# A change to a kernel

A Trainium2 kernel in raw Bass. Each change is traced through the code before it is run; then its result is given, and at the end why.

## The inputs

From the reference program:

~~~python
kernel_name = 'mk_recurrent_d1_jaxref_r4_1a1044'
_drawn_inputs = setup_inputs
def setup_inputs(seed: int=0):
    np.random.seed(seed)
    _w = jnp.asarray
    def _L0_attn_setup():
        import jax, jax.numpy as jnp
        import numpy as np
        BASE_THETA = 0.5
        K_DOP = 0.2
        K_NOR = 0.15
        K_SERO = 0.1
        DIM = 256
        key = jax.random.key(seed)
        ks = jax.random.split(key, 9)
        scale = 1.0 / np.sqrt(DIM)
        x = jax.random.normal(ks[0], (2, 512, DIM), dtype=jnp.float32)
        Wq = jax.random.normal(ks[1], (DIM, DIM), dtype=jnp.float32) * scale
        bq = jnp.zeros((DIM,), dtype=jnp.float32)
        Wk = jax.random.normal(ks[2], (DIM, DIM), dtype=jnp.float32) * scale
        bk = jnp.zeros((DIM,), dtype=jnp.float32)
        Wv = jax.random.normal(ks[3], (DIM, DIM), dtype=jnp.float32) * scale
        bv = jnp.zeros((DIM,), dtype=jnp.float32)
        Wo = jax.random.normal(ks[4], (DIM, DIM), dtype=jnp.float32) * scale
        bo = jnp.zeros((DIM,), dtype=jnp.float32)
        return {'x': x, 'Wq': Wq, 'bq': bq, 'Wk': Wk, 'bk': bk, 'Wv': Wv, 'bv': bv, 'Wo': Wo, 'bo': bo}
    _L0_attn_in = _L0_attn_setup()
    def _L0_ffn_setup():
        import jax, jax.numpy as jnp
        import numpy as np
        B, S, D, E, H = (4, 512, 256, 8, 1024)
        key = jax.random.key(seed)
        ks = jax.random.split(key, 7)
        scale_d = 1.0 / np.sqrt(D)
        scale_h = 1.0 / np.sqrt(H)
        return {'x': jax.random.normal(ks[0], (B, S, D), dtype=jnp.float32), 'Wr': jax.random.uniform(ks[1], (D, E), jnp.float32, -scale_d, scale_d), 'br': jnp.zeros((E,), jnp.float32), 'W1': jax.random.uniform(ks[2], (E, D, H), jnp.float32, -scale_d, scale_d), 'b1': jax.random.uniform(ks[3], (E, H), jnp.float32, -scale_d, scale_d), 'W2': jax.random.uniform(ks[4], (E, H, D), jnp.float32, -scale_h, scale_h), 'b2': jax.random.uniform(ks[5], (E, D), jnp.float32, -scale_h, scale_h)}
    _L0_ffn_in = _L0_ffn_setup()
    _d = {'L0_attn_x': _L0_attn_in['x'], 'L0_attn_Wq': _L0_attn_in['Wq'], 'L0_attn_bq': _L0_attn_in['bq'], 'L0_attn_Wk': _L0_attn_in['Wk'], 'L0_attn_bk': _L0_attn_in['bk'], 'L0_attn_Wv': _L0_attn_in['Wv'], 'L0_attn_bv': _L0_attn_in['bv'], 'L0_attn_Wo': _L0_attn_in['Wo'], 'L0_attn_bo': _L0_attn_in['bo'], 'L0_ffn_Wr': _L0_ffn_in['Wr'], 'L0_ffn_br': _L0_ffn_in['br'], 'L0_ffn_W1': _L0_ffn_in['W1'], 'L0_ffn_b1': _L0_ffn_in['b1'], 'L0_ffn_W2': _L0_ffn_in['W2'], 'L0_ffn_b2': _L0_ffn_in['b2']}
    _x0 = _d['L0_attn_x']
    _d['L0_attn_x'] = jax.random.normal(jax.random.fold_in(jax.random.key(seed), 1), (4, 1024, 256), dtype=_x0.dtype)
    del _x0
    return _d
def setup_inputs(seed=0):
    import zlib
    import numpy as np
    out = dict(_drawn_inputs(seed))
    spreads = {'L0_attn_bq': (0.0, 0.8),
     'L0_attn_bk': (0.0, 0.8),
     'L0_attn_bv': (0.0, 0.8),
     'L0_attn_bo': (0.0, 0.8),
     'L0_ffn_br': (0.0, 0.612)}
    factors = {'L0_attn_Wq': 4.104,
     'L0_attn_Wk': 3.927,
     'L0_attn_Wv': 3.808,
     'L0_attn_Wo': 3.193,
     'L0_ffn_Wr': 3.069,
     'L0_ffn_W1': 3.018,
     'L0_ffn_b1': 8.0,
     'L0_ffn_W2': 2.841,
     'L0_ffn_b2': 8.0}
    for name, (base, spread) in spreads.items():
        noise = np.random.default_rng([zlib.crc32(name.encode()), seed]).standard_normal(out[name].shape)
        drawn = base * np.exp(spread * noise) if base else spread * noise
        out[name] = jnp.asarray(drawn.astype(out[name].dtype))
    for name, factor in factors.items():
        out[name] = (out[name] * factor).astype(out[name].dtype)
    return out
~~~

## The kernel

This version passes the check below. Parts that the changes do not touch are left out, as marked.

~~~python
from contextlib import ExitStack
import concourse.bass as bass
from concourse import mybir
P = 128
F32 = mybir.dt.float32
F32R = mybir.dt.float32r
I32 = mybir.dt.int32
ALU = mybir.AluOpType
ACT = mybir.ActivationFunctionType
X = mybir.AxisListType.X
LN_EPS = 1e-5
BASE_THETA, K_SIGMOID, K_TANH, K_RELU = 0.5, 0.2, 0.15, 0.1
def block_attention_moe(nc, x, Wq, bq, Wk, bk, Wv, bv, Wo, bo, Wr, br, W1, b1, W2, b2, out):
    B, S, D = x.shape
    E, _, H = W1.shape
    DC = D // P
    HC = H // P
    TPB = S // P
    NT = B * TPB
    MAX_TILES = NT + E - 1
    HALF = S // 2
    AHEAD = 2
    TABLE = MAX_TILES + AHEAD
    SM = E + 2
    VW = D + 2
# ... lines 26 to 28 left out
    REGION = (NT + 1) * P
    sorted_x = nc.dram_tensor("sorted_x", (E * REGION, D), F32, kind="Internal").ap()
    sorted_g = nc.dram_tensor("sorted_g", (MAX_TILES * P, D), F32, kind="Internal").ap()
    with ExitStack() as ctx:
        def sb(name, shape, dt=F32):
            return ctx.enter_context(nc.sbuf_tensor(name, shape, dt))
        def sem(name):
            return ctx.enter_context(nc.semaphore(name))
        ps = ctx.enter_context(nc.psum_tensor("ps", [P, 8, 512], F32))
        ident = sb("ident", [P, P])
        before = sb("before", [P, P])
# ... lines 40 to 44 left out
        BQ, BK, BV = 0, DC, 2 * DC
# ... lines 46 to 64 left out
        slot_g = sb("slot_g", [P, NT], I32)
        first_tile = sb("first_tile", [P, E + 1], I32)
        last_tile = sb("last_tile", [P, E], I32)
        zero_row = sb("zero_row", [P, E], I32)
# ... lines 69 to 74 left out
        const_pe, const_act, const_dve = sem("const_pe"), sem("const_act"), sem("const_dve")
        zeros_ready, filled, tail_filled = sem("zeros_ready"), sem("filled"), sem("tail_filled")
        passed = sem("passed")
        var_ready, std_ready, ln_step = sem("var_ready"), sem("std_ready"), sem("ln_step")
        xn_ready, xn_kept = sem("xn_ready"), sem("xn_kept")
        lnT_done, lnT_hi, lnT_lo = sem("lnT_done"), sem("lnT_hi"), sem("lnT_lo")
        logits_done, sort_step = sem("logits_done"), sem("sort_step")
        onehot_ready, ranks_done = sem("onehot_ready"), sem("ranks_done")
        carry_ready, counts_done = sem("carry_ready"), sem("counts_done")
        slots_ready, tables_ready, slot_g_ready = sem("slots_ready"), sem("tables_ready"), sem("slot_g_ready")
        scattered = sem("scattered")
        w1_in, w2_in, b1_in, b1_ready = sem("w1_in"), sem("w2_in"), sem("b1_in"), sem("b1_ready")
        w1_split, w2_split = sem("w1_split"), sem("w2_split")
        row_in, rowT_done, rowT_hi, rowT_ready = (sem("row_in"), sem("rowT_done"), sem("rowT_hi"),
                                                  sem("rowT_ready"))
        hid_done, hid_biased, gelu_done = sem("hid_done"), sem("hid_biased"), sem("gelu_done")
        hidT_done, hidT_hi0, hidT_hi1, hidT_ready = (sem("hidT_done"), sem("hidT_hi0"), sem("hidT_hi1"),
                                                     sem("hidT_ready"))
        y_done, y_biased, y_tanh, g_ready, g_stored = (sem("y_done"), sem("y_biased"),
                                                       sem("y_tanh"), sem("g_ready"),
                                                       sem("g_stored"))
        cur_in = sem("cur_in")
        prep_done, prep_hi, prep_ready = sem("prep_done"), sem("prep_hi"), sem("prep_ready")
        c_ready = sem("c_ready")
        scores_done, tanhs_done, acts_done = sem("scores_done"), sem("tanhs_done"), sem("acts_done")
# ... lines 100 to 129 left out
        after = sb("after", [P, E, TABLE])
# ... lines 131 to 133 left out
        with ExitStack() as experts:
            def ex(name, shape, dt=F32):
                return experts.enter_context(nc.sbuf_tensor(name, shape, dt))
# ... lines 137 to 163 left out
        S_BANK, PT_BANK, O_BANK = 0, 4, 6
        HID_BANK, HT_BANK, ROW_BANK, Y_BANK = 0, 2, 4, 5
        JT, JU, JV = 4, 4, TPB // 2
        JOBS = JT + JU + JV
        JV0, JV1 = range(JT + JU, JT + JU + JV // 2), range(JT + JU + JV // 2, JOBS)
        def prep_ps(q):
            if q < JT + JU:
                return ps[:, S_BANK + q % 4, :]
            return ps[:, PT_BANK + q - (JT + JU), :]
        KA = K_SIGMOID / 2
        KT, KR = K_TANH / KA, K_RELU / KA
        def wait_apart(engine, semaphore, value):
            engine.wait_ge(semaphore, value)
            engine.sem_inc(passed, 1)
        @block.sync
        def _(sp):
# ... lines 180 to 187 left out
            with sp.Fori(0, E) as e:
                z = sp.value_load(zero_row[0:1, bass.ds(e, 1)], min_val=0, max_val=E * REGION - P)
                sp.dma_start(sorted_x[bass.ds(z, P), :], zeros[:, :]).then_inc(filled, 16)
            sp.wait_ge(filled, 16 * E)
            sp.wait_ge(scattered, 16 * NT)
            def load_row(t):
                start = sp.value_load(tile_row[0:1, bass.ds(t, 1)], min_val=0, max_val=E * REGION - P)
                sp.dma_start(row[:, :], sorted_x[bass.ds(start, P), :]).then_inc(row_in, 16)
            load_row(0)
            sp.dma_start(sorted_g[NT * P:, :].rearrange("(i p) d -> p i d", p=P),
                         zeros[:, :].rearrange("p (a d) -> p a d", a=1)
                         .to_broadcast([P, MAX_TILES - NT, D])).then_inc(tail_filled, 16)
            sp.wait_ge(rowT_done, 1)
            load_row(1)
# ... lines 202 to 206 left out
            def store_g(t):
                sp.wait_ge(g_ready, t + 1)
                sp.dma_start(sorted_g[bass.ds(t * P, P), :], g_sb[:, :]).then_inc(g_stored, 16)
            sp.wait_ge(rowT_done, 2)
            load_row(AHEAD)
# ... lines 212 to 219 left out
            def batch(b, last):
                if not last:
                    sp.wait_ge(prep_done, b * JOBS + JT)
                    sp.dma_start(xn_cur[:, :, :], xn_all[:, bass.ds(b * TPB + TPB, TPB), :]
                                 ).then_inc(cur_in, 16)
                for j in range(TPB):
                    sp.wait_ge(out_ready, b * TPB + j + 1)
                    sp.dma_start(out_rows[bass.ds(b * S + j * P, P), :], g_tile[:, j % 2, :]
                                 ).then_inc(out_sent[j % 2], 16)
                    if not (last and j + 2 >= TPB):
                        sp.dma_start(x_tile[:, j % 2, :], x_rows[bass.ds(b * S + (j + 2) * P, P), :]
                                     ).then_inc(xt_in[j % 2], 16)
            with sp.Fori(0, B - 1) as b:
                batch(b, False)
            batch(B - 1, True)
            for j in range(2):
                sp.wait_ge(out_sent[j], 16 * NT // 2)
        @block.gpsimd
        def _(pool):
            nc.gpsimd.memset(zeros[:, :], 0.0).then_inc(zeros_ready, 1)
            nc.gpsimd.memset(ident[:, :], 0.0).then_inc(pool_step, 1)
            nc.gpsimd.memset(before[:, :], 1.0).then_inc(pool_step, 1)
            pool.wait_ge(pool_step, 2)
            nc.gpsimd.affine_select(out=ident[:, :], in_=ident[:, :], compare_op=ALU.not_equal, fill=1.0,
                                    base=0, pattern=[[-1, P]], channel_multiplier=1).then_inc(masks_ready, 1)
            nc.gpsimd.affine_select(out=before[:, :], in_=before[:, :], compare_op=ALU.is_gt, fill=0.0,
                                    base=0, pattern=[[1, P]], channel_multiplier=-1).then_inc(masks_ready, 1)
            nc.gpsimd.iota(expert_id[:, :, :], pattern=[[1, E], [0, NT]], base=0, channel_multiplier=0,
                           allow_small_or_imprecise_dtypes=True).then_inc(masks_ready, 1)
            nc.gpsimd.iota(tile_id[:, :], pattern=[[1, TABLE]], base=0, channel_multiplier=0,
                           allow_small_or_imprecise_dtypes=True).then_inc(masks_ready, 1)
            def load_w1(e):
                pool.dma_start(w1_raw[:, :, :], W1[bass.ds(e, 1)].rearrange(
                    "a (c p) n -> p (a c) n", p=P)).then_inc(w1_in, 16)
            def load_w2(e):
                pool.dma_start(w2_raw[:, :, :], W2[bass.ds(e, 1)].rearrange(
                    "a (c p) n -> p (a c) n", p=P)).then_inc(w2_in, 16)
            def load_b1(e, par):
                pool.dma_start(b1_all[par][:, :], b1[bass.ds(e, 1), :].to_broadcast([P, H])).then_inc(b1_in, 16)
            def split(e, hi, lo, raw, landed, split_done):
                wait_apart(pool, landed, e * 16 + 16)
                nc.gpsimd.tensor_copy(hi[:, :, :], raw[:, :, :]).then_inc(split_done, 1)
                wait_apart(pool, split_done, e * 2 + 1)
                nc.gpsimd.tensor_tensor(lo[:, :, :], raw[:, :, :], hi[:, :, :].bitcast(F32), ALU.subtract
                                        ).then_inc(split_done, 1)
                wait_apart(pool, split_done, e * 2 + 2)
            def weights(e, par, free, more):
                if free:
                    tiles = pool.value_load(first_tile[0:1, bass.ds(e - 1, 1)], min_val=1, max_val=MAX_TILES)
                    wait_apart(pool, hid_biased, tiles * 2)
                load_b1(e, par)
                split(e, w1_hi[par], w1_lo[par], w1_raw, w1_in, w1_split)
                pool.wait_ge(b1_in, e * 16 + 16)
                pool.sem_inc(b1_ready, 1)
                if more:
                    load_w1(e + 1)
                if free:
                    wait_apart(pool, y_done, tiles)
                split(e, w2_hi[par], w2_lo[par], w2_raw, w2_in, w2_split)
                if more:
                    load_w2(e + 1)
            load_w1(0)
            load_w2(0)
            weights(0, 0, False, True)
            for b in range(B):
                pool.wait_ge(slots_ready, b + 1)
                pool.wait_ge(xn_kept, b + 1)
                for i in range(b * TPB, (b + 1) * TPB):
                    pool.indirect_dma_start(sorted_x, bass.IndirectOffsetOnAxis(ap=slot_i[:, i:i + 1], axis=0),
                                            xn_all[:, i, :], None).then_inc(scattered, 16)
            weights(1, 1, False, True)
            pool.wait_ge(tables_ready, 1)
            with pool.Fori(1, E // 2 - 1) as pair:
                for par in range(2):
                    weights(pair * 2 + par, par, True, True)
            for par in range(2):
                weights(E - 2 + par, par, True, par == 0)
            pool.sem_inc(w1_split, 2)
            pool.sem_inc(b1_ready, 1)
            total = pool.value_load(first_tile[0:1, E:E + 1], min_val=E, max_val=MAX_TILES)
            wait_apart(pool, g_stored, total * 16 + 16)
            pool.wait_ge(slot_g_ready, 1)
            def gather(n, par):
                nc.gpsimd.tensor_copy(slot_cur[:, par:par + 1], slot_g[:, bass.ds(n, 1)]).then_inc(slot_ready, 1)
                wait_apart(pool, slot_ready, n + 1)
                pool.indirect_dma_start(g_tile[:, par, :], None, sorted_g,
                                        bass.IndirectOffsetOnAxis(ap=slot_cur[:, par:par + 1], axis=0)
                                        ).then_inc(g_in[par], 16)
            for n in range(2):
                gather(n, n)
            pool.sem_inc(scaled, 2)
            def batch(b, last):
                for j in range(TPB):
# ... lines 313 to 315 left out
                    pool.wait_ge(g_in[par], turn * 16)
                    nc.gpsimd.tensor_tensor(g_tile[:, par, :], half_s[:, par, :], g_tile[:, par, :],
                                            ALU.mult).then_inc(scaled, 1)
                    pool.wait_ge(scaled, n + 3)
                    pool.wait_ge(xt_in[par], turn * 16)
                    nc.gpsimd.tensor_tensor(g_tile[:, par, :], g_tile[:, par, :], x_tile[:, par, :],
                                            ALU.add).then_inc(out_ready, 1)
                    if not (last and j + 2 >= TPB):
                        wait_apart(pool, out_sent[par], turn * 16)
                        gather(n + 2, par)
            with pool.Fori(0, B - 1) as b:
                batch(b, False)
            batch(B - 1, True)
        @block.scalar
        def _(act):
            for first, src in ((BQ, bq), (BK, bk), (BV, bv)):
                act.dma_start(bias_rows[first:first + DC, :], src.rearrange("(c p) -> c p", p=P)).then_inc(small_in, 16)
            act.dma_start(bo_row[:, :], bo.rearrange("(a d) -> a d", a=1)).then_inc(small_in, 16)
            act.dma_start(br_all[:, :], br.rearrange("(a e) -> a e", a=1).to_broadcast([P, E])).then_inc(small_in, 16)
            act.dma_start(small_w[:, :, 0:E], chunked(Wr)).then_inc(small_in, 16)
            for dst, src in ((wo_raw, Wo), (wk_raw, Wk), (wq_raw, Wq), (wv_raw, Wv)):
                act.dma_start(dst[:, :, 0:D], chunked(src)).then_inc(qkvo_in, 16)
            act.dma_start(b2_all[:, :], b2.rearrange("e (a d) -> a (e d)", a=1).to_broadcast([P, E * D])
                          ).then_inc(b2_in, 16)
            act.wait_ge(zeros_ready, 1)
            nc.scalar.activation(warm[:, 0:1], zeros[:, 0:1], ACT.Sqrt)
            act.wait_ge(const_pe, 3)
            for m in range(DC):
                nc.scalar.activation(M_hi[:, m, :], ps[:, 2 + m, 0:D], ACT.Copy)
            nc.scalar.activation(G_hi[:, :, :], ps[:, 5, :].rearrange("p (m d) -> p m d", m=DC), ACT.Copy
                                 ).then_inc(const_act, 1)
            def square_root(b):
                act.wait_ge(var_ready, b + 1)
                nc.scalar.activation(std[:, :], std[:, :], ACT.Sqrt).then_inc(std_ready, 1)
            def ln_batch(b, more):
                for q in range(4):
                    act.wait_ge(lnT_done, b * 4 + q + 1)
                    nc.scalar.activation(xnT_hi[:, q // 2, (q % 2) * HALF:(q % 2 + 1) * HALF], ps[:, q, :],
                                         ACT.Copy).then_inc(lnT_hi, 1)
                if more:
                    square_root(b + 1)
                nc.scalar.activation(xn_all[:, bass.ds(b * TPB, TPB), :], xn_cur[:, :, :], ACT.Copy
                                     ).then_inc(xn_kept, 1)
            square_root(0)
            with act.Fori(0, B - 1) as b:
                ln_batch(b, True)
            ln_batch(B - 1, False)
            def row_high(t):
                act.wait_ge(rowT_done, t + 1)
                nc.scalar.activation(rowT_h[:, :, :], ps[:, ROW_BANK, 0:D].rearrange("p (c n) -> p c n", c=DC),
                                     ACT.Copy).then_inc(rowT_hi, 1)
            def gelus(t):
                for h in range(2):
                    part = hid[:, h * HALF:(h + 1) * HALF]
                    act.wait_ge(hid_biased, t * 2 + h + 1)
                    nc.scalar.activation(part, part, ACT.Gelu).then_inc(gelu_done, 1)
            nc.scalar.activation(warm[:, 1:2], zeros[:, 0:1], ACT.Gelu)
            act.wait_ge(tables_ready, 1)
            row_high(0)
            gelus(0)
            row_high(1)
            total = act.value_load(first_tile[0:1, E:E + 1], min_val=E, max_val=MAX_TILES)
            with act.Fori(0, total) as t:
                act.wait_ge(hidT_done, t * 2 + 2)
                nc.scalar.activation(hidT_h[:, HC // 2:, :], ps[:, HT_BANK + 1, :].rearrange(
                    "p (c n) -> p c n", n=P), ACT.Copy).then_inc(hidT_hi1, 1)
                gelus(t + 1)
                row_high(t + AHEAD)
                act.wait_ge(y_biased, t + 1)
                nc.scalar.activation(y_t[:, :], y_sb[:, :], ACT.Tanh, scale=0.5).then_inc(y_tanh, 1)
            nc.scalar.activation(warm[:, 2:3], zeros[:, 0:1], ACT.Exp)
            def high(n_batch, jobs):
                for q in jobs:
                    act.wait_ge(prep_done, n_batch * JOBS + q + 1)
                    if q < JT:
                        nc.scalar.activation(xnT_hi[:, q // 2, (q % 2) * HALF:(q % 2 + 1) * HALF], prep_ps(q),
                                             ACT.Copy).then_inc(prep_hi, 1)
                    elif q < JT + JU:
                        m, h = divmod(q - JT, 2)
                        nc.scalar.activation(u_hi[:, m, h * HALF:(h + 1) * HALF], prep_ps(q), ACT.Identity,
                                             bias=r_col[:, m:m + 1]).then_inc(prep_hi, 1)
                    else:
                        i = 2 * (q - JT - JU)
                        nc.scalar.activation(v_hi[:, i:i + 2, 0:D], prep_ps(q).rearrange("p (i d) -> p i d", d=D),
                                             ACT.Copy).then_inc(prep_hi, 1)
            def tanhs(n, j, h):
                bank, cols = ps[:, S_BANK + 2 * (j % 2) + h, :], slice(h * HALF, (h + 1) * HALF)
                act.wait_ge(scores_done, n * 2 + h + 1)
                nc.scalar.activation(theta[:, j % 2, cols], bank, ACT.Tanh, bias=c_cur[:, 1, j:j + 1], scale=0.5)
                nc.scalar.activation(tanh_s[:, cols], bank, ACT.Tanh, bias=c_cur[:, 0, j:j + 1]
                                     ).then_inc(tanhs_done, 1)
            def relu(j, h):
                nc.scalar.activation(relu_s[:, h * HALF:(h + 1) * HALF], ps[:, S_BANK + 2 * (j % 2) + h, :], ACT.Relu,
                                     bias=c_cur[:, 0, j:j + 1], scale=KR).then_inc(acts_done, 1)
            def exps(n, j):
                act.wait_ge(theta_done, n + 1)
                for h in range(2):
                    part = theta[:, j % 2, h * HALF:(h + 1) * HALF]
                    nc.scalar.activation(part, part, ACT.Exp, bias=neg_max[:, j % 2, 1:2], scale=-1.0
                                         ).then_inc(exp_done, 1)
            assert KR == 1.0
            def acts(n, j):
                for h in range(2):
                    tanhs(n, j, h)
                    relu(j, h)
            def transposed_high(n, j):
                act.wait_ge(pT_done, n * 2 + 2)
                nc.scalar.activation(pT_hi[j % 2][:, TPB // 2:, :], ps[:, PT_BANK + 1, :].rearrange(
                    "p (c n) -> p c n", n=P), ACT.Copy).then_inc(pT_hi1, 1)
            def begin_batch(nb):
                act.wait_ge(c_ready, nb + 1)
                acts(nb * TPB, 0)
                high(nb, JV0)
                exps(nb * TPB, 0)
# ... lines 430 to 451 left out
        def _(pe):
            mm = nc.tensor.matmul
            def product(dst, a_hi, a_lo, b_hi, b_lo, first, last):
                mm(dst, a_hi, b_hi, start=first, stop=False)
                mm(dst, a_hi, b_lo, start=False, stop=False)
                return mm(dst, a_lo, b_hi, start=False, stop=last)
# ... lines 458 to 483 left out
            for ec in range(DC):
                mm(ps[:, 6, 0:D], bv_wide[:, ec, :], woT[:, ec, :], start=ec == 0, stop=False)
            mm(ps[:, 6, 0:D], ones[0:1, :], bo_row[:, :], start=False, stop=True).then_inc(const_pe, 1)
            pe.wait_ge(const_dve, 2)
            with pe.Fori(0, B) as b:
# ... lines 489 to 496 left out
                for i in range(TPB):
                    cols, dst = slice(i * P, (i + 1) * P), ps[:, 4, i * 2 * SM:(i + 1) * 2 * SM]
                    mm(dst, xnT_hi[:, 0, cols], R_parts[:, 0, :, :], start=True, stop=False)
                    for k in range(DC):
                        mm(dst[:, 0:SM], xnT_lo[:, k, cols], R_parts[:, k, 0, :], start=False, stop=False)
                    last = mm(dst, xnT_hi[:, 1, cols], R_parts[:, 1, :, :], start=False, stop=True)
                last.then_inc(logits_done, 1)
                ranks = ps[:, 5, 0:E * TPB]
                pe.wait_ge(onehot_ready, b + 1)
                mm(ranks, before[:, :], onehot[:, :, 1:], start=True, stop=False)
                mm(ranks, ones[:, :], running[:, :, 0:TPB], start=False, stop=True).then_inc(ranks_done, 1)
            pe.wait_ge(carry_ready, 1)
            mm(ps[:, 6, 0:E], ones[:, :], onehot[:, :, 0], start=True, stop=True).then_inc(counts_done, 1)
            def turn_row(t):
                pe.wait_ge(row_in, t * 16 + 16)
                for k in range(DC):
                    last = nc.tensor.transpose(ps[:, ROW_BANK, k * P:(k + 1) * P], row[:, k * P:(k + 1) * P],
                                               ident[:, :])
                last.then_inc(rowT_done, 1)
            def hidden(t, par):
                pe.wait_ge(rowT_ready, t + 1)
                for h in range(2):
                    for k in range(DC):
                        cols = slice(h * HALF, (h + 1) * HALF)
                        last = product(ps[:, HID_BANK + h, :], rowT_h[:, k, :], rowT_l[:, k, :],
                                       w1_hi[par][:, k, cols], w1_lo[par][:, k, cols], k == 0, k == DC - 1)
                    last.then_inc(hid_done, 1)
            def tile(t, par, next_par):
                for h in range(2):
                    pe.wait_ge(gelu_done, t * 2 + h + 1)
                    for i in range(h * 4, h * 4 + 4):
                        last = nc.tensor.transpose(ps[:, HT_BANK + h, (i % 4) * P:(i % 4 + 1) * P],
                                                   hid[:, i * P:(i + 1) * P], ident[:, :])
                    last.then_inc(hidT_done, 1)
                hidden(t + 1, next_par)
                turn_row(t + AHEAD)
                for i in range(HC):
                    if i % 4 == 0:
                        pe.wait_ge(hidT_ready, t * 2 + i // 4 + 1)
                    last = product(ps[:, Y_BANK, 0:D], hidT_h[:, i, :], hidT_l[:, i, :],
                                   w2_hi[par][:, i, :], w2_lo[par][:, i, :], i == 0, i == HC - 1)
                last.then_inc(y_done, 1)
            pe.wait_ge(tables_ready, 1)
            turn_row(0)
            pe.wait_ge(w1_split, 2)
            hidden(0, 0)
            turn_row(1)
            with pe.Fori(0, E // 2) as pair:
                for par in range(2):
                    e = pair * 2 + par
                    wait_apart(pe, w2_split, e * 2 + 2)
                    t0 = pe.value_load(first_tile[0:1, bass.ds(e, 1)], min_val=0, max_val=MAX_TILES - 1)
                    t1 = pe.value_load(last_tile[0:1, bass.ds(e, 1)], min_val=0, max_val=MAX_TILES - 1)
                    with pe.If(t0 < t1):
                        with pe.Fori(t0, t1) as t:
                            tile(t, par, par)
                    wait_apart(pe, w1_split, e * 2 + 4)
                    tile(t1, par, 1 - par)
            total = pe.value_load(first_tile[0:1, E:E + 1], min_val=E, max_val=MAX_TILES)
            wait_apart(pe, rowT_ready, total + AHEAD)
            def prepare(nb, jobs):
                for q in jobs:
                    bank = prep_ps(q)
                    if q < JT:
                        if q == 0:
                            pe.wait_ge(cur_in, nb * 16 + 16)
                        k, i0 = q // 2, (q % 2) * 4
                        for i in range(4):
                            last = nc.tensor.transpose(bank[:, i * P:(i + 1) * P],
                                                       xn_cur[:, i0 + i, k * P:(k + 1) * P], ident[:, :])
                    elif q < JT + JU:
                        if q == JT:
                            pe.wait_ge(prep_ready, nb * JOBS + JT)
                        m, h = divmod(q - JT, 2)
                        for k in range(DC):
                            rows, cols = slice(m * P, (m + 1) * P), slice(h * HALF, (h + 1) * HALF)
                            last = product(bank, M_hi[:, k, rows], M_lo[:, k, rows],
                                           xnT_hi[:, k, cols], xnT_lo[:, k, cols], k == 0, k == DC - 1)
                    else:
                        for i in range(2):
                            tile = 2 * (q - JT - JU) + i
                            cols = slice(tile * P, (tile + 1) * P)
                            for k in range(DC):
                                last = product(bank[:, i * D:(i + 1) * D], xnT_hi[:, k, cols], xnT_lo[:, k, cols],
                                               G_hi[:, k, :], G_lo[:, k, :], k == 0, k == DC - 1)
                    last.then_inc(prep_done, 1)
            def scores(n, j):
                for h in range(2):
                    for k in range(DC):
                        rows, cols = slice(j * P, (j + 1) * P), slice(h * HALF, (h + 1) * HALF)
                        last = product(ps[:, S_BANK + 2 * (j % 2) + h, :], u_hi[:, k, rows], u_lo[:, k, rows],
                                       xnT_hi[:, k, cols], xnT_lo[:, k, cols], k == 0, k == DC - 1)
                    last.then_inc(scores_done, 1)
            def transposes(n, j):
                for h in range(2):
                    pe.wait_ge(exp_done, n * 2 + h + 1)
                    for i in range(4):
                        last = nc.tensor.transpose(
                            ps[:, PT_BANK + h, i * P:(i + 1) * P],
                            theta[:, j % 2, h * HALF + i * P:h * HALF + (i + 1) * P], ident[:, :])
                    last.then_inc(pT_done, 1)
            def values(n, j):
                for i in range(TPB):
                    if i % 4 == 0:
                        pe.wait_ge(pT_ready, n * 2 + i // 4 + 1)
                    last = product(ps[:, O_BANK + j % 2, 0:VW], pT_hi[j % 2][:, i, :], pT_lo[j % 2][:, i, :],
                                   v_hi[:, i, :], v_lo[:, i, :], i == 0, i == TPB - 1)
                last.then_inc(pv_done, 1)
            def first_scores(nb):
                pe.wait_ge(prep_ready, nb * JOBS + JT + JU)
                scores(nb * TPB, 0)
                prepare(nb, JV0)
# ... lines 609 to 639 left out
        def _(dve):
            v = nc.vector
            steps = [0]
            def step(ins):
                steps[0] += 1
                ins.then_inc(dve_step, 1)
                dve.wait_ge(dve_step, steps[0])
# ... lines 647 to 674 left out
            LN_STEPS, SORT_STEPS = 3, 11
            def statistics(b):
                dve.wait_ge(x_ready, b + 1)
                for i in range(TPB):
                    last = v.bn_stats(stats[:, i, :], xn_all[:, bass.ds(b * TPB + i, 1), :])
                last.then_inc(ln_step, 1)
                wait_apart(dve, ln_step, b * LN_STEPS + 1)
                for i in range(TPB):
                    last = v.bn_aggr(mean_var[:, i, :], stats[:, i, :])
                last.then_inc(ln_step, 1)
                dve.wait_ge(ln_step, b * LN_STEPS + 2)
                v.tensor_scalar(std[:, :], mean_var[:, :, 1], LN_EPS, None, ALU.add).then_inc(var_ready, 1)
            def normalize(b):
                dve.wait_ge(std_ready, b + 1)
                v.reciprocal(rstd[:, :], std[:, :]).then_inc(ln_step, 1)
                wait_apart(dve, ln_step, b * LN_STEPS + 3)
                for i in range(TPB):
                    last = v.tensor_scalar(xn_cur[:, i, :], xn_all[:, bass.ds(b * TPB + i, 1), :],
                                           mean_var[:, i, 0:1], rstd[:, i:i + 1], ALU.subtract, ALU.mult)
                last.then_inc(xn_ready, 1)
# ... lines 695 to 701 left out
                def then(ins):
                    count[0] += 1
                    ins.then_inc(sort_step, 1)
                    wait_apart(dve, sort_step, b * SORT_STEPS + count[0])
# ... lines 706 to 732 left out
            def low_ln(b):
                for q in range(4):
                    cols = slice((q % 2) * HALF, (q % 2 + 1) * HALF)
                    dve.wait_ge(lnT_hi, b * 4 + q + 1)
                    v.tensor_tensor(xnT_lo[:, q // 2, cols], ps[:, q, :], xnT_hi[:, q // 2, cols].bitcast(F32),
                                    ALU.subtract).then_inc(lnT_lo, 1)
# ... lines 739 to 751 left out
            counts = ps[:, 6, 0:E]
            step(v.tensor_scalar(tiles_i[:, 0, :], counts, float(P - 1), None, ALU.add))
            step(v.tensor_scalar(tiles_i[:, 1, :], tiles_i[:, 0, :], 7, None, ALU.arith_shift_right))
            step(v.tensor_scalar(tiles_f[:, 0, :], tiles_i[:, 1, :], 1.0, None, ALU.max))
            step(v.tensor_tensor_scan(tiles_f[:, 1, :], ones[:, 0:E], tiles_f[:, 0, :], 0.0, ALU.mult, ALU.add))
            v.scalar_tensor_tensor(zero_row[:, :], expert_id[:, :, 0], float(REGION), counts, ALU.mult, ALU.add)
            v.memset(first_tile[:, 0:1], 0)
            v.memset(gap[:, 0:1], 0.0)
            v.tensor_copy(first_tile[:, 1:E + 1], tiles_f[:, 1, :])
            v.tensor_scalar(last_tile[:, :], tiles_f[:, 1, :], -1.0, None, ALU.add)
            v.tensor_scalar(last_used[:, :], tiles_f[:, 1, E - 1:E], -1.0, None, ALU.add)
            v.tensor_scalar(gap[:, 1:E], tiles_f[:, 0, 0:E - 1], float(-P), float(REGION), ALU.mult, ALU.add)
            step(v.tensor_tensor(tiles_f[:, 2, :], tiles_f[:, 1, :], tiles_f[:, 0, :], ALU.subtract))
            step(v.tensor_scalar(used_tile[:, :], tile_id[:, :], last_used[:, 0:1], None, ALU.min))
            step(v.tensor_tensor(after[:, :, :], over_experts(used_tile[:, :], TABLE),
                                 over_tiles(tiles_f[:, 2, :], TABLE), ALU.is_ge))
            step(v.tensor_tensor(after[:, :, :], after[:, :, :], over_tiles(gap[:, :], TABLE), ALU.mult))
            step(v.tensor_reduce(skipped[:, :], by_token(after[:, :, :]), X, ALU.add))
            v.scalar_tensor_tensor(tile_row[:, :], used_tile[:, :], float(P), skipped[:, :], ALU.mult, ALU.add
                                   ).then_inc(tables_ready, 1)
            step(v.tensor_scalar(tag_all[:, :], tag_all[:, :], float(E), None, ALU.add))
            step(v.tensor_tensor(chosen[:, :, :], over_experts(tag_all[:, :], NT), expert_id[:, :, :], ALU.is_equal))
            step(v.tensor_tensor(chosen[:, :, :], chosen[:, :, :], over_tiles(tiles_f[:, 2, :], NT), ALU.mult))
            step(v.tensor_reduce(first_slot[:, :], by_token(chosen[:, :, :]), X, ALU.add))
            v.scalar_tensor_tensor(slot_g[:, :], first_slot[:, :], float(P), rank_all[:, :], ALU.mult, ALU.add
                                   ).then_inc(slot_g_ready, 1)
            def row_low(t):
                dve.wait_ge(rowT_hi, t + 1)
                v.tensor_tensor(rowT_l[:, :, :], ps[:, ROW_BANK, 0:D].rearrange("p (c n) -> p c n", c=DC),
                                rowT_h[:, :, :].bitcast(F32), ALU.subtract).then_inc(rowT_ready, 1)
            def add_b1(t, par):
                for h in range(2):
                    cols = slice(h * HALF, (h + 1) * HALF)
                    dve.wait_ge(hid_done, t * 2 + h + 1)
                    v.tensor_tensor(hid[:, cols], ps[:, HID_BANK + h, :], b1_all[par][:, cols], ALU.add
                                    ).then_inc(hid_biased, 1)
            def tile(t, e, next_par):
                hid_bank = [ps[:, HT_BANK + h, :].rearrange("p (c n) -> p c n", n=P) for h in range(2)]
                dve.wait_ge(hidT_done, t * 2 + 1)
                v.tensor_copy(hidT_h[:, 0:4, :], hid_bank[0]).then_inc(hidT_hi0, 1)
                dve.wait_ge(hidT_hi0, t + 1)
                v.tensor_tensor(hidT_l[:, 0:4, :], hid_bank[0], hidT_h[:, 0:4, :].bitcast(F32), ALU.subtract
                                ).then_inc(hidT_ready, 1)
                dve.wait_ge(hidT_hi1, t + 1)
                v.tensor_tensor(hidT_l[:, 4:8, :], hid_bank[1], hidT_h[:, 4:8, :].bitcast(F32), ALU.subtract
                                ).then_inc(hidT_ready, 1)
                add_b1(t + 1, next_par)
                row_low(t + AHEAD)
                dve.wait_ge(y_done, t + 1)
                v.tensor_tensor(y_sb[:, :], ps[:, Y_BANK, 0:D], b2_all[:, bass.ds(e * D, D)], ALU.add
                                ).then_inc(y_biased, 1)
                dve.wait_ge(y_tanh, t + 1)
                dve.wait_ge(g_stored, t * 16 + 16)
                v.scalar_tensor_tensor(g_sb[:, :], y_t[:, :], 1.0, y_sb[:, :], ALU.add, ALU.mult
                                       ).then_inc(g_ready, 1)
            dve.wait_ge(slot_g_ready, 1)
            dve.wait_ge(b2_in, 16)
            dve.wait_ge(b1_ready, 1)
            row_low(0)
            add_b1(0, 0)
            row_low(1)
            with dve.Fori(0, E // 2) as pair:
                for par in range(2):
                    e = pair * 2 + par
                    t0 = dve.value_load(first_tile[0:1, bass.ds(e, 1)], min_val=0, max_val=MAX_TILES - 1)
                    t1 = dve.value_load(last_tile[0:1, bass.ds(e, 1)], min_val=0, max_val=MAX_TILES - 1)
                    with dve.If(t0 < t1):
                        with dve.Fori(t0, t1) as t:
                            tile(t, e, par)
                    wait_apart(dve, b1_ready, e + 2)
                    tile(t1, e, 1 - par)
            def low(nb, jobs):
                for q in jobs:
                    dve.wait_ge(prep_hi, nb * JOBS + q + 1)
                    if q < JT:
                        cols = slice((q % 2) * HALF, (q % 2 + 1) * HALF)
                        v.tensor_tensor(xnT_lo[:, q // 2, cols], prep_ps(q), xnT_hi[:, q // 2, cols].bitcast(F32),
                                        ALU.subtract).then_inc(prep_ready, 1)
                    elif q < JT + JU:
                        m, h = divmod(q - JT, 2)
                        cols = slice(h * HALF, (h + 1) * HALF)
                        v.scalar_tensor_tensor(u_lo[:, m, cols], prep_ps(q), r_col[:, m:m + 1],
                                               u_hi[:, m, cols].bitcast(F32), ALU.add, ALU.subtract
                                               ).then_inc(prep_ready, 1)
                    else:
                        i = 2 * (q - JT - JU)
                        v.tensor_tensor(v_lo[:, i:i + 2, 0:D], prep_ps(q).rearrange("p (i d) -> p i d", d=D),
                                        v_hi[:, i:i + 2, 0:D].bitcast(F32), ALU.subtract).then_inc(prep_ready, 1)
            def batch_c(nb):
                v.tensor_copy(c_cur[:, 0, :], c_all[:, bass.ds(nb * TPB, TPB)])
                v.tensor_scalar(c_cur[:, 1, :], c_all[:, bass.ds(nb * TPB, TPB)], 0.5, None, ALU.mult
                                ).then_inc(c_ready, 1)
            def thetas(n, j):
# ... lines 845 to 858 left out
            def finish(n, j):
                dve.wait_ge(pv_done, n + 1)
                v.reciprocal(rden[:, j % 2:j % 2 + 1], ps[:, O_BANK + j % 2, D:D + 1]).then_inc(rden_ready, 1)
                dve.wait_ge(rden_ready, n + 1)
                dve.wait_ge(scaled, n + 1)
                v.scalar_tensor_tensor(half_s[:, j % 2, :], ps[:, O_BANK + j % 2, 0:D], rden[:, j % 2:j % 2 + 1], attn_const[:, :],
                                       ALU.mult, ALU.add).then_inc(half_s_ready, 1)
            def transposed_parts(n, j):
                dve.wait_ge(pT_done, n * 2 + 1)
                bank = [ps[:, PT_BANK + h, :].rearrange("p (c n) -> p c n", n=P) for h in range(2)]
                hi, lo = pT_hi[j % 2], pT_lo[j % 2]
                v.tensor_copy(hi[:, 0:4, :], bank[0]).then_inc(pT_hi0, 1)
                dve.wait_ge(pT_hi0, n + 1)
                v.tensor_tensor(lo[:, 0:4, :], bank[0], hi[:, 0:4, :].bitcast(F32), ALU.subtract).then_inc(pT_ready, 1)
                dve.wait_ge(pT_hi1, n + 1)
                v.tensor_tensor(lo[:, 4:8, :], bank[1], hi[:, 4:8, :].bitcast(F32), ALU.subtract).then_inc(pT_ready, 1)
            def batch(b, last):
                for j in range(TPB):
# ... lines 877 to 903 left out
_INS = ['L0_attn_x', 'L0_attn_Wq', 'L0_attn_bq', 'L0_attn_Wk', 'L0_attn_bk', 'L0_attn_Wv', 'L0_attn_bv', 'L0_attn_Wo',
        'L0_attn_bo', 'L0_ffn_Wr', 'L0_ffn_br', 'L0_ffn_W1', 'L0_ffn_b1', 'L0_ffn_W2', 'L0_ffn_b2']
def kernel(**inputs):
# ... lines 907 to 912 left out
    for name in _INS:
        a = _np.ascontiguousarray(inputs[name])
        arrays[f"in_{name}_dram"] = a
        args.append(nc.dram_tensor(f"in_{name}_dram", a.shape, _mybir.dt.from_np(a.dtype), kind="ExternalInput").ap())
    shape = tuple(inputs['L0_attn_x'].shape)
    args.append(nc.dram_tensor("out_0_dram", shape, F32, kind="ExternalOutput").ap())
# ... lines 919 to 922 left out
~~~

## The check

Each version is built for the chip and then run in the instruction-level simulator with its race detector on. The run must end, and the outputs must be finite and agree with the reference within bounds. A version can fail by a data race, a semaphore race, a deadlock, NaN or inf, wrong values, a read of memory that it has not written, or a refusal by the build. The simulator fills memory that was never written with NaN and refuses most reads of bytes that still belong to an earlier tile.

## Change 1, to the kernel above

~~~diff
--- before.py
+++ after.py
@@ -84,6 +84,7 @@
         slots_ready, tables_ready, slot_g_ready = sem("slots_ready"), sem("tables_ready"), sem("slot_g_ready")
         scattered = sem("scattered")
         w1_in, w2_in, b1_in, b1_ready = sem("w1_in"), sem("w2_in"), sem("b1_in"), sem("b1_ready")
+        w1_high, w2_high = sem("w1_high"), sem("w2_high")
         w1_split, w2_split = sem("w1_split"), sem("w2_split")
         row_in, rowT_done, rowT_hi, rowT_ready = (sem("row_in"), sem("rowT_done"), sem("rowT_hi"),
                                                   sem("rowT_ready"))
@@ -256,26 +257,22 @@
                     "a (c p) n -> p (a c) n", p=P)).then_inc(w2_in, 16)
             def load_b1(e, par):
                 pool.dma_start(b1_all[par][:, :], b1[bass.ds(e, 1), :].to_broadcast([P, H])).then_inc(b1_in, 16)
-            def split(e, hi, lo, raw, landed, split_done):
-                wait_apart(pool, landed, e * 16 + 16)
-                nc.gpsimd.tensor_copy(hi[:, :, :], raw[:, :, :]).then_inc(split_done, 1)
-                wait_apart(pool, split_done, e * 2 + 1)
+            def low_weights(e, hi, lo, raw, high_done, split_done):
+                wait_apart(pool, high_done, e + 1)
                 nc.gpsimd.tensor_tensor(lo[:, :, :], raw[:, :, :], hi[:, :, :].bitcast(F32), ALU.subtract
                                         ).then_inc(split_done, 1)
-                wait_apart(pool, split_done, e * 2 + 2)
+                wait_apart(pool, split_done, e + 1)
             def weights(e, par, free, more):
                 if free:
                     tiles = pool.value_load(first_tile[0:1, bass.ds(e - 1, 1)], min_val=1, max_val=MAX_TILES)
                     wait_apart(pool, hid_biased, tiles * 2)
                 load_b1(e, par)
-                split(e, w1_hi[par], w1_lo[par], w1_raw, w1_in, w1_split)
+                low_weights(e, w1_hi[par], w1_lo[par], w1_raw, w1_high, w1_split)
                 pool.wait_ge(b1_in, e * 16 + 16)
                 pool.sem_inc(b1_ready, 1)
                 if more:
                     load_w1(e + 1)
-                if free:
-                    wait_apart(pool, y_done, tiles)
-                split(e, w2_hi[par], w2_lo[par], w2_raw, w2_in, w2_split)
+                low_weights(e, w2_hi[par], w2_lo[par], w2_raw, w2_high, w2_split)
                 if more:
                     load_w2(e + 1)
             load_w1(0)
@@ -294,7 +291,7 @@
                     weights(pair * 2 + par, par, True, True)
             for par in range(2):
                 weights(E - 2 + par, par, True, par == 0)
-            pool.sem_inc(w1_split, 2)
+            pool.sem_inc(w1_split, 1)
             pool.sem_inc(b1_ready, 1)
             total = pool.value_load(first_tile[0:1, E:E + 1], min_val=E, max_val=MAX_TILES)
             wait_apart(pool, g_stored, total * 16 + 16)
@@ -356,7 +353,15 @@
                     square_root(b + 1)
                 nc.scalar.activation(xn_all[:, bass.ds(b * TPB, TPB), :], xn_cur[:, :, :], ACT.Copy
                                      ).then_inc(xn_kept, 1)
+            def high_w1(e, par):
+                act.wait_ge(w1_in, e * 16 + 16)
+                nc.scalar.activation(w1_hi[par][:, :, :], w1_raw[:, :, :], ACT.Copy).then_inc(w1_high, 1)
+            def high_w2(e, par):
+                act.wait_ge(w2_in, e * 16 + 16)
+                nc.scalar.activation(w2_hi[par][:, :, :], w2_raw[:, :, :], ACT.Copy).then_inc(w2_high, 1)
             square_root(0)
+            high_w1(0, 0)
+            high_w2(0, 0)
             with act.Fori(0, B - 1) as b:
                 ln_batch(b, True)
             ln_batch(B - 1, False)
@@ -369,20 +374,42 @@
                     part = hid[:, h * HALF:(h + 1) * HALF]
                     act.wait_ge(hid_biased, t * 2 + h + 1)
                     nc.scalar.activation(part, part, ACT.Gelu).then_inc(gelu_done, 1)
+            high_w1(1, 1)
+            high_w2(1, 1)
             nc.scalar.activation(warm[:, 1:2], zeros[:, 0:1], ACT.Gelu)
             act.wait_ge(tables_ready, 1)
             row_high(0)
             gelus(0)
             row_high(1)
-            total = act.value_load(first_tile[0:1, E:E + 1], min_val=E, max_val=MAX_TILES)
-            with act.Fori(0, total) as t:
+            def tile(t, weights=()):
                 act.wait_ge(hidT_done, t * 2 + 2)
                 nc.scalar.activation(hidT_h[:, HC // 2:, :], ps[:, HT_BANK + 1, :].rearrange(
                     "p (c n) -> p c n", n=P), ACT.Copy).then_inc(hidT_hi1, 1)
+                if weights:
+                    high_w1(*weights)
                 gelus(t + 1)
                 row_high(t + AHEAD)
+                if weights:
+                    high_w2(*weights)
                 act.wait_ge(y_biased, t + 1)
                 nc.scalar.activation(y_t[:, :], y_sb[:, :], ACT.Tanh, scale=0.5).then_inc(y_tanh, 1)
+            def bounds(e):
+                return (act.value_load(first_tile[0:1, bass.ds(e, 1)], min_val=0, max_val=MAX_TILES - 1),
+                        act.value_load(first_tile[0:1, bass.ds(e + 1, 1)], min_val=1, max_val=MAX_TILES))
+            t0, t1 = bounds(0)
+            with act.Fori(t0, t1) as t:
+                tile(t)
+            with act.Fori(0, E // 2 - 1) as pair:
+                for par in range(2):
+                    e = pair * 2 + par + 1
+                    t0, t1 = bounds(e)
+                    tile(t0, (e + 1, par))
+                    with act.If(t0 + 1 < t1):
+                        with act.Fori(t0 + 1, t1) as t:
+                            tile(t)
+            t0, t1 = bounds(E - 1)
+            with act.Fori(t0, t1) as t:
+                tile(t)
             nc.scalar.activation(warm[:, 2:3], zeros[:, 0:1], ACT.Exp)
             def high(n_batch, jobs):
                 for q in jobs:
@@ -521,13 +548,15 @@
                         last = product(ps[:, HID_BANK + h, :], rowT_h[:, k, :], rowT_l[:, k, :],
                                        w1_hi[par][:, k, cols], w1_lo[par][:, k, cols], k == 0, k == DC - 1)
                     last.then_inc(hid_done, 1)
-            def tile(t, par, next_par):
+            def tile(t, par, next_par, ends=None):
                 for h in range(2):
                     pe.wait_ge(gelu_done, t * 2 + h + 1)
                     for i in range(h * 4, h * 4 + 4):
                         last = nc.tensor.transpose(ps[:, HT_BANK + h, (i % 4) * P:(i % 4 + 1) * P],
                                                    hid[:, i * P:(i + 1) * P], ident[:, :])
                     last.then_inc(hidT_done, 1)
+                if ends is not None:
+                    wait_apart(pe, w1_split, ends + 2)
                 hidden(t + 1, next_par)
                 turn_row(t + AHEAD)
                 for i in range(HC):
@@ -538,20 +567,19 @@
                 last.then_inc(y_done, 1)
             pe.wait_ge(tables_ready, 1)
             turn_row(0)
-            pe.wait_ge(w1_split, 2)
+            pe.wait_ge(w1_split, 1)
             hidden(0, 0)
             turn_row(1)
             with pe.Fori(0, E // 2) as pair:
                 for par in range(2):
                     e = pair * 2 + par
-                    wait_apart(pe, w2_split, e * 2 + 2)
+                    wait_apart(pe, w2_split, e + 1)
                     t0 = pe.value_load(first_tile[0:1, bass.ds(e, 1)], min_val=0, max_val=MAX_TILES - 1)
                     t1 = pe.value_load(last_tile[0:1, bass.ds(e, 1)], min_val=0, max_val=MAX_TILES - 1)
                     with pe.If(t0 < t1):
                         with pe.Fori(t0, t1) as t:
                             tile(t, par, par)
-                    wait_apart(pe, w1_split, e * 2 + 4)
-                    tile(t1, par, 1 - par)
+                    tile(t1, par, 1 - par, e)
             total = pe.value_load(first_tile[0:1, E:E + 1], min_val=E, max_val=MAX_TILES)
             wait_apart(pe, rowT_ready, total + AHEAD)
             def prepare(nb, jobs):
@@ -785,7 +813,7 @@
                     dve.wait_ge(hid_done, t * 2 + h + 1)
                     v.tensor_tensor(hid[:, cols], ps[:, HID_BANK + h, :], b1_all[par][:, cols], ALU.add
                                     ).then_inc(hid_biased, 1)
-            def tile(t, e, next_par):
+            def tile(t, e, next_par, ends=False):
                 hid_bank = [ps[:, HT_BANK + h, :].rearrange("p (c n) -> p c n", n=P) for h in range(2)]
                 dve.wait_ge(hidT_done, t * 2 + 1)
                 v.tensor_copy(hidT_h[:, 0:4, :], hid_bank[0]).then_inc(hidT_hi0, 1)
@@ -795,6 +823,8 @@
                 dve.wait_ge(hidT_hi1, t + 1)
                 v.tensor_tensor(hidT_l[:, 4:8, :], hid_bank[1], hidT_h[:, 4:8, :].bitcast(F32), ALU.subtract
                                 ).then_inc(hidT_ready, 1)
+                if ends:
+                    wait_apart(dve, b1_ready, e + 2)
                 add_b1(t + 1, next_par)
                 row_low(t + AHEAD)
                 dve.wait_ge(y_done, t + 1)
@@ -818,8 +848,7 @@
                     with dve.If(t0 < t1):
                         with dve.Fori(t0, t1) as t:
                             tile(t, e, par)
-                    wait_apart(dve, b1_ready, e + 2)
-                    tile(t1, e, 1 - par)
+                    tile(t1, e, 1 - par, True)
             def low(nb, jobs):
                 for q in jobs:
                     dve.wait_ge(prep_hi, nb * JOBS + q + 1)
~~~

### Trace

1. The hunks, in order.
 - Semaphores `w1_high` and `w2_high` are added.
 - Pool's `split` becomes `low_weights`: the copy into `hi` and the wait on `w1_in`/`w2_in` go, and the split count becomes one per expert. Pool's `y_done` wait goes.
 - The closing `sem_inc(w1_split, 2)` becomes 1.
 - Act gains `high_w1` and `high_w2`, writing `w1_hi[par]`/`w2_hi[par]` from `w1_raw`/`w2_raw`: experts 0 and 1 before the tile loop, experts 2 to 7 inside it.
 - Act's single tile loop is cut up per expert through `bounds`.
 - PE's `w1_split` wait moves into `tile` behind the transposes, and its counts change.
 - DVE's `b1_ready` wait moves into `tile`.

2. Operands. E = 8, DC = 2, HC = 8. `w1_raw[:, :, :]` has 2 x 1024 elements per partition, `w2_raw` 8 x 256. Both are SBUF operands, and an ACTIVATE may read and write SBUF. The `hi` tensors are read as F32 through `bitcast(F32)`, as `rowT_h` is, which Act already fills by `ACT.Copy` before DVE subtracts. The residual is taken from the rounded value Act wrote, so hi + lo still gives raw. The Trainium skill's page "ScalarE: Activation LUTs" says copy is in every table set, so the Gelu phase is not disturbed.

3. Do Act's pieces cover every tile once? First `bounds(0)`: [0, f1). Then pair = 0..2 and par = 0..1 give e = 1..6, each running `tile(t0, ...)` and then [t0+1, t1) under `act.If(t0 + 1 < t1)`. Finally e = 7: [f7, f8). Index e + 1 reaches 8, and `first_tile` has E + 1 = 9 columns. Each expert has at least one tile by `1.0, None, ALU.max`, so the two unguarded loops are non-empty. The loads follow `act.wait_ge(tables_ready, 1)`, and `first_tile` is written before that increment with waited `step` instructions between. The set 0..total-1 is complete.

4. Parity. For e = 1, par = 0, Act fills expert 2 into `w1_hi[0]`; for e = 6, par = 1, expert 7 into `w1_hi[1]`. Pool's loop starts at pair = 1 with `weights(pair * 2 + par, par, ...)`, giving expert 2 parity 0, and the calls `weights(E - 2 + par, par, ...)` after the loop end with expert 7 parity 1. They agree.

5. Can Act overwrite `w1_hi[0]` while PE still reads expert 0? Expert 0's last real hidden product is `hidden(f1 - 1)`. Act's `tile(f1, (2, 0))` first waits `hidT_done` >= 2*f1 + 2, incremented by PE transposes of tile f1, issued after `hidden(f1)` and so after `hidden(f1 - 1)`. "TensorE: Matmul & The Clock Gate" states that matmuls complete in program order. A middle case, expert 5 into parity 1, is filled in `tile(f4, (5, 1))`, after `hidden(f4 - 1)`, the last use of expert 3. Closed.

6. Pool also reads `w1_hi[0]` for expert 0 in its subtraction. That raises `w1_split` to 1, and PE waits 1 before `hidden(0, 0)`. For expert e + 1, PE waits `ends + 2` = e + 2 before its first hidden product. Act's overwrite lies behind PE and hence behind Pool's read.

7. The removed Pool `y_done` wait guarded `w2_hi` and `w2_lo`. For expert 2 it required tile f1 - 1's Y product. Now Act writes `w2_hi[0]` behind `hidT_done` of tile f1; PE issues those transposes after the Y product of tile f1 - 1. Pool writes `w2_lo[0]` only after `w2_high` >= 3, which follows Act's write. The new chain is as strong. For `w1_lo`, `hid_biased` >= 2*f(e-1) remains too, and that same wait protects `b1_all`.

8. Raw buffers. `load_w1(e + 1)` is issued after Pool has waited `w1_high` >= e + 1 and `w1_split` >= e + 1, so both readers are done. The same holds for w2. Only one load per semaphore is in flight: Act's wait at 16e + 16 is met only by load e, because load e + 1 starts after Act's copy. This avoids the partial-increment hazard in the DMA page of the Trainium skill. `w1_high` counts 1 to 8 from one engine, each ordered by that handshake.

9. Counts. `w1_split`: Pool gives 8, plus the closing 1, so 9. PE's last call has ends = 7 and waits 9. `w2_split`: PE waits e + 1, at most 8. `b1_ready`: 8 + 1 = 9 against DVE's e + 2 = 9. PE's waits at e = 0 are `w2_split` 1, then `w1_split` 2, the latter from `weights(1, 1, ...)`. The count for each expert matches its split.

10. Start-up cycle? Act runs `square_root(0)`, then waits `w1_in` 16 and `w2_in` 16. Pool issues both loads before its first `w1_high` wait. Pool then passes `w1_high` 1, loads w1 of expert 1, passes `w2_high` 1, loads w2 of expert 1, and only then waits `slots_ready` and `xn_kept`. Act delivers `xn_kept` after `ln_batch` and then fills expert 1, whose loads are already issued. No cycle.

11. Steady state with one tile in expert e, t = f(e) = t1. PE transposes t and raises `hidT_done`, then waits `w1_split` e + 2. Act's wait on `hidT_done` passes; it copies hidT and fills w1 of e + 1. Its load was issued in Pool's `weights(e)` after w1's low part. Pool must have left `weights(e)`, needing `w2_high` >= e + 1, given in Act's first tile of e - 1. Pool then needs `hid_biased` 2*f(e), which DVE gave in tile f(e) - 1. It splits w1 and raises `b1_ready`.

12. PE then issues `hidden(t + 1)` and `turn_row(t + 2)`; DVE, past its moved `b1_ready` wait, biases. Act's `gelus(t + 1)` and `row_high(t + 2)` pass, and `high_w2` gets a load issued in `weights(e)`. PE's Y product of tile t needs only expert e's w2. The next expert's `w2_split` wait is met by Pool after Act's `high_w2`, which does not need the later transposes. Had the PE or DVE wait stayed ahead of the tile, Act would have lacked `hidT_done`; both were moved. No cycle. SP's row-load lines are partly left out and unchanged.

13. Does DVE's moved wait still guard `b1_all[next_par]`? It stands before `add_b1(t + 1, next_par)`, the first read. `hidT` work above it touches no bias. Closed.

14. Act now writes `w1_hi[1]` after its last `ln_batch`, where Pool wrote it after `slots_ready` too. Sharing of those bytes with an earlier buffer would matter, but the allocation lines are left out. In the printed nesting, `experts` opens after the `sb` allocations. After the experts, Act's attention writes stand behind `prep_done`, hence PE's `w1_split` 9 and `w2_split` 8 waits, which cover Pool's last reads.

15. Balance: no fault found. The riskiest new access is Act's overwrite of `w2_hi[par]` with Pool's `y_done` wait gone; `act.wait_ge(hidT_done, t * 2 + 2)` closes it through PE order. Remaining doubt lies in the hidden allocations and in runtime expressions such as `t0 + 1 < t1`. A pass is expected.

Verdict before the run: it passes the check (chance of passing: 86 in 100).

### Result

The version passed the check.

## Why change 1 passed

A near version deadlocked:

~~~text
DeadlockException: Deadlock detected!
simulate(): machine quiescent with 6 timeline(s) still parked — deadlock:
  Core 0: PL waits for ACT, ACT waits for PE, PE waits for PL.
  The program has branches, so an instruction said to be still to come may never run.
  Core 0: PL is stuck at I-642 (EventSemaphore, just before kernel.py:262): w1_high (Sem140) is 7 and must be >= 8. ACT I-1170 (Activation, kernel.py:358) adds 1 on each pass of its loop, and ACT is stuck in that loop at I-1239; 1 more instruction would add to it.
[cut]
~~~

From that version to this one (the hunks that bear on the fault; 4 others are left out):

~~~diff
--- before.py
+++ after.py
@@ -354,11 +354,13 @@
                 nc.scalar.activation(xn_all[:, bass.ds(b * TPB, TPB), :], xn_cur[:, :, :], ACT.Copy
                                      ).then_inc(xn_kept, 1)
-            def high_weights(e, par):
+            def high_w1(e, par):
                 act.wait_ge(w1_in, e * 16 + 16)
                 nc.scalar.activation(w1_hi[par][:, :, :], w1_raw[:, :, :], ACT.Copy).then_inc(w1_high, 1)
+            def high_w2(e, par):
                 act.wait_ge(w2_in, e * 16 + 16)
                 nc.scalar.activation(w2_hi[par][:, :, :], w2_raw[:, :, :], ACT.Copy).then_inc(w2_high, 1)
             square_root(0)
-            high_weights(0, 0)
+            high_w1(0, 0)
+            high_w2(0, 0)
             with act.Fori(0, B - 1) as b:
                 ln_batch(b, True)
@@ -383,8 +386,10 @@
                 nc.scalar.activation(hidT_h[:, HC // 2:, :], ps[:, HT_BANK + 1, :].rearrange(
                     "p (c n) -> p c n", n=P), ACT.Copy).then_inc(hidT_hi1, 1)
+                if weights:
+                    high_w1(*weights)
                 gelus(t + 1)
                 row_high(t + AHEAD)
                 if weights:
-                    high_weights(*weights)
+                    high_w2(*weights)
                 act.wait_ge(y_biased, t + 1)
                 nc.scalar.activation(y_t[:, :], y_sb[:, :], ACT.Tanh, scale=0.5).then_inc(y_tanh, 1)
@@ -544,5 +549,5 @@
                                        w1_hi[par][:, k, cols], w1_lo[par][:, k, cols], k == 0, k == DC - 1)
                     last.then_inc(hid_done, 1)
-            def tile(t, par, next_par):
+            def tile(t, par, next_par, ends=None):
                 for h in range(2):
                     pe.wait_ge(gelu_done, t * 2 + h + 1)
@@ -551,4 +556,6 @@
                                                    hid[:, i * P:(i + 1) * P], ident[:, :])
                     last.then_inc(hidT_done, 1)
+                if ends is not None:
+                    wait_apart(pe, w1_split, ends + 2)
                 hidden(t + 1, next_par)
                 turn_row(t + AHEAD)
@@ -573,6 +580,5 @@
                         with pe.Fori(t0, t1) as t:
                             tile(t, par, par)
-                    wait_apart(pe, w1_split, e + 2)
-                    tile(t1, par, 1 - par)
+                    tile(t1, par, 1 - par, e)
             total = pe.value_load(first_tile[0:1, E:E + 1], min_val=E, max_val=MAX_TILES)
             wait_apart(pe, rowT_ready, total + AHEAD)
~~~

The risk is an expert with a single tile, where `t0` equals `t1`. Act fills expert e + 1 inside that tile, Pool subtracts only after `w1_high`, and PE needs `w1_split` before that expert's hidden product.

In this version PE raises `hidT_done` first and only then runs `wait_apart(pe, w1_split, ends + 2)`. Act passes `act.wait_ge(hidT_done, t * 2 + 2)` and runs `high_w1(*weights)` before `gelus(t + 1)`, so Pool can finish the split.

The near version had `wait_apart(pe, w1_split, e + 2)` ahead of `tile(t1, par, 1 - par)`. Its message gives the ring PL, ACT, PE, with `w1_high` at 7 and 8 needed. That is expert 7's high part, due in expert 6's first tile. Expert 6 likely had one tile: PE withheld its transposes until `w1_split` 8, and Act lacked `hidT_done`.

Moving the PE wait alone would not do. The near Act ran `gelus(t + 1)` before `high_weights`, and with one tile those need `hidden(t + 1)`, which needs the same split (not run). The rule comes from code and message: each engine issues in order, so a producer may not stand behind a wait that its consumer satisfies only after it has received the product.

Overwrite safety holds because `hidT_done` of the expert's first tile follows PE's last products of the expert before.

On a chip. No chip run of this version is shown, and a pass in the simulator leaves that open.

The trace in hindsight. The forecast was right; steps 11 and 12 decided it, with step 5 for the overwrite. Step 11 is false in "which DVE gave in tile f(e) - 1": the count 2*f(e) is completed by `add_b1(t + 1, next_par)` in tile f(e) - 2, or by `add_b1(0, 0)` when f(e) is 1. Step 12 is false in "Had the PE or DVE wait stayed ahead": only PE raises `hidT_done`, and its transposes of tile t need nothing from DVE's tile t, so a DVE wait left ahead closes no ring (not run). Step 12 also omits that Act's `high_w1` must precede `gelus(t + 1)`. Step 14 rests partly on left-out allocations. The pass settles, for the simulator, those and the branch expression doubted in step 15.

To carry over. When a producer step moves into another engine's per-tile loop, trace the group with exactly one tile: check that the consumer signals the producer before waiting for its data, and that the producer's step precedes its own waits on that consumer's later work.
